# A change to a kernel

A Trainium2 kernel in raw Bass. Each change is traced through the code before it is run; then its result is given, and at the end why.

## The inputs

The reference program's inputs, by name, type and shape:

~~~text
x: float32 [2, 512, 512]
ctx_2048: float32 [2, 1024, 512]
mask_BxS2_bk0: bool [2, 1024]
L0_attn_wq: float32 [512, 2048]
L0_attn_wk: float32 [512, 512]
L0_attn_wv: float32 [512, 128]
L0_attn_wo: float32 [512, 512]
L0_ffn_Wg: float32 [2, 512, 8]
L0_ffn_bg: float32 [2, 8]
L0_ffn_Wup: float32 [6, 512, 256]
L0_ffn_bup: float32 [6, 256]
L0_ffn_Wsw: float32 [6, 256, 256]
L0_ffn_bsw: float32 [6, 256]
L0_ffn_Wdn: float32 [6, 256, 512]
L0_ffn_bdn: float32 [6, 512]
L0_ffn_Wsu: float32 [512, 512]
L0_ffn_bsu: float32 [512]
L0_ffn_Wsa: float32 [256, 256]
L0_ffn_bsa: float32 [256]
L0_ffn_Wsd: float32 [512, 512]
L0_ffn_bsd: float32 [512]
L1_attn_W_Q: float32 [16, 512, 128]
L1_attn_W_K: float32 [16, 512, 128]
L1_attn_W_V: float32 [16, 512, 128]
L1_attn_W_O: float32 [16, 128, 512]
L1_attn_b_Q: float32 [16, 128]
L1_attn_b_K: float32 [16, 128]
L1_attn_b_V: float32 [16, 128]
L1_attn_b_O: float32 [512]
L1_ffn_W1: float32 [7, 512, 512]
L1_ffn_Wg: float32 [7, 512, 512]
L1_ffn_W2: float32 [7, 512, 512]
L1_ffn_Ws1: float32 [512, 512]
L1_ffn_Wsg: float32 [512, 512]
L1_ffn_Ws2: float32 [512, 512]
L1_ffn_gate_w: float32 [512, 7]
L1_ffn_gate_b: float32 [7]
L1_ffn_biases: float32 [7]
~~~

## The kernel

This version passes the check below. Parts that the changes do not touch are left out, as marked.

~~~python
from contextlib import ExitStack
import numpy as np
import concourse.bass as bass
from concourse import mybir
ALU = mybir.AluOpType
ACT = mybir.ActivationFunctionType
AX = mybir.AxisListType
F32 = mybir.dt.float32
F16 = mybir.dt.float16
F32R = mybir.dt.float32r
BF16 = mybir.dt.bfloat16
U8 = mybir.dt.uint8
# ... lines 13 to 15 left out
B, S, D = 2, 512, 512
NT = B * S // P
KD = D // P
QT = S // P
# ... lines 20 to 22 left out
DQK = 128
KVH = 4
REP = H // KVH
DV = D // H
# ... lines 27 to 33 left out
XS = 2.0 ** 5
WS = 2.0 ** 8
PS_ = 2.0 ** 10
# ... lines 37 to 39 left out
def need(engine, sem, value):
    if isinstance(value, int) and value <= 0:
        return
    engine.wait_ge(sem, value)
# ... lines 44 to 52 left out
class Core:
    def __init__(self, nc, ctx, inputs, out):
# ... lines 55 to 60 left out
        self.ident = self.sb(ctx, "ident", [P, P], F32)
# ... lines 62 to 67 left out
        self.values = (nc.dram_tensor("values_hi", [B, CT * P, H * (DV + 1)], F16, kind="Internal").ap(),
                       nc.dram_tensor("values_lo", [B, CT * P, D], F16, kind="Internal").ap())
        self.rows = nc.dram_tensor("rows", [B * S, D], F32, kind="Internal").ap()
# ... lines 71 to 101 left out
class Norm:
    LATE = 3
    def __init__(self, c, ctx, ready, banks, to=None, norm=True, X=None, store=False):
# ... lines 105 to 159 left out
    def low(self, dve, t):
        part = (slice(None), slice(None), slice(t * P, (t + 1) * P))
        dve.wait_ge(self.xt_hi, t + 1)
        self.c.nc.vector.scalar_tensor_tensor(out=self.XTl[part], in0=self.bank(t).rearrange("p (k q) -> p k q", k=KD),
                                              scalar=self.scale, in1=plain(self.XTh[part]), op0=ALU.mult,
                                              op1=ALU.subtract).then_inc(self.xt_lo, 1)
# ... lines 166 to 192 left out
class GateInput:
# ... lines 194 to 201 left out
    def load(self, sp):
        sp.dma_start(self.w32[:], self.wg.rearrange("(k p) n -> p k n", p=P)).then_inc(self.arrived, 16)
        sp.dma_start(self.bb[:], self.bias.partition_broadcast(P)).then_inc(self.arrived, 16)
    def split(self, dve):
# ... lines 206 to 208 left out
        self.c.nc.vector.tensor_tensor(self.wl[:], self.w32[:], plain(self.wh[:]), ALU.subtract).then_inc(self.parts, 1)
class Gate:
# ... lines 211 to 214 left out
        self.XTh, self.XTl, _ = c.wide
# ... lines 216 to 233 left out
        of = self.inputs[r]
# ... lines 235 to 256 left out
    def choose(self, dve, r):
# ... lines 258 to 274 left out
        v.tensor_tensor(E[:], G[:], over_e(m), ALU.subtract).then_inc(self.shifted, 1)
# ... lines 276 to 286 left out
class RouterInput:
# ... lines 288 to 294 left out
        self.before32, self.before, self.ones = sb("before32", [P, P + NT + 1]), sb("before", [P, P], BF16), sb("ones", [P, P], BF16)
        self.arrived = ctx.enter_context(c.nc.semaphore("route_arrived"))
        self.parts = ctx.enter_context(c.nc.semaphore("route_parts"))
    def load(self, sp):
        c = self.c
        sp.dma_start(self.w32[:], self.wg.rearrange("(k p) n -> p k n", p=P)).then_inc(self.arrived, 16)
        sp.dma_start(self.bb[:], self.bias.partition_broadcast(P)).then_inc(self.arrived, 16)
        sp.dma_start(self.sel_b[:], self.selection.partition_broadcast(P)).then_inc(self.arrived, 16)
        sp.dma_start(self.below[:], c.inp["c_below"].partition_broadcast(P)).then_inc(self.arrived, 16)
        sp.dma_start(self.small[:], c.inp["c_small"].partition_broadcast(P)).then_inc(self.arrived, 16)
        sp.dma_start(self.before32[:], c.inp["c_before"]).then_inc(self.arrived, 16)
    def split(self, dve):
# ... lines 307 to 310 left out
        nc.vector.scalar_tensor_tensor(out=self.wl[:], in0=self.w32[:], scalar=WS, in1=self.wh[:],
                                       op0=ALU.mult, op1=ALU.subtract).then_inc(self.parts, 1)
        nc.vector.tensor_copy(self.before[:], self.before32[:, 0:P]).then_inc(self.parts, 1)
        nc.vector.memset(self.ones[:], 1.0).then_inc(self.parts, 1)
class Router:
# ... lines 316 to 323 left out
        self.c, self.of = c, of
        self.wh, self.wl, self.bb, self.sel_b, self.below = of.wh, of.wl, of.bb, of.sel_b, of.below
        self.small, self.before, self.ones = of.small, of.before, of.ones
# ... lines 327 to 334 left out
        self.slot, self.order = sb("slot", [P, NT, n]), sb("order", [P, NT, n])
# ... lines 336 to 353 left out
        self.tokens, self.to = sb("tokens", [P, TILES], U32), sb("to", [P, TILES], U32)
# ... lines 355 to 359 left out
        self.ring, self.due = sb("ring", [1, TILES], I32), sb("due", [1, TILES], I32)
# ... lines 361 to 429 left out
    def select(self, dve):
# ... lines 431 to 433 left out
        over = lambda a: a[:].unsqueeze(2).broadcast_to([P, NT, n])
# ... lines 435 to 441 left out
        v.tensor_tensor(E[:], G[:], over(m), ALU.subtract).then_inc(self.shifted, 1)
# ... lines 443 to 529 left out
    def weigh(self, dve):
        v, n, E, m = self.c.nc.vector, self.Q, self.E, self.m
        link = lambda i: self.link(dve, i)
        over = lambda a: a[:].unsqueeze(2).broadcast_to([P, NT, n])
# ... lines 534 to 547 left out
        v.tensor_tensor(low, self.share[:], high, ALU.subtract).then_inc(self.weighed, 1)
# ... lines 549 to 552 left out
class SharedFront:
# ... lines 554 to 563 left out
    def load(self, sp, i, stack):
        sp.dma_start(self.staged(stack).rearrange("p (k n) -> p k n", k=KD),
                     self.dram[i][NE - 1].rearrange("(k p) n -> p k n", p=P)).then_inc(self.arrived[i], 16)
# ... lines 567 to 571 left out
    def split_lo(self, dve, i, stack):
        dve.wait_ge(self.hi, i + 1)
        self.c.nc.vector.scalar_tensor_tensor(out=self.part(2 * i + 1), in0=self.staged(stack), scalar=WS, in1=self.part(2 * i),
                                              op0=ALU.mult, op1=ALU.subtract).then_inc(self.ready, 1)
def phase_ffn1(c, W, gate, shared, **end):
# ... lines 577 to 580 left out
    with ExitStack() as ctx:
# ... lines 582 to 619 left out
        def _(sp):
            for w in w_in:
                sp.sem_inc(w, 16)
            for n in range(2, LOADS):
                if n == 3:
                    sp.dma_start(c.rows.rearrange("(t p) d -> p t d", p=P), c.X[:]).then_inc(rows_stored, 16)
# ... lines 626 to 830 left out
        def _(dve):
            def split_lo(n):
# ... lines 833 to 835 left out
                nc.vector.scalar_tensor_tensor(out=flat(WB[:, slot, 2 * i + 1]), in0=flat(st[:, n % 2]), scalar=WS,
                                               in1=flat(WB[:, slot, 2 * i]), op0=ALU.mult, op1=ALU.subtract).then_inc(w_ready, 1)
# ... lines 838 to 843 left out
            def shared_low(b, m):
                dve.wait_ge(gh_done, before_shared(b * KD + m) + 1)
                nc.vector.tensor_tensor(Gl[:, m, :], g32[:], Gh[:, m, :], ALU.subtract).then_inc(gl_done, 1)
            def x_low(j):
                dve.wait_ge(x_hi, j + 1)
                nc.vector.scalar_tensor_tensor(out=tl[:, j % 2], in0=c.PS[:, XTU, :].rearrange("p (k q) -> p k q", k=KD),
                                               scalar=XS, in1=th[:, j % 2], op0=ALU.mult, op1=ALU.subtract).then_inc(x_lo, 1)
            def g_low(j):
                part = (slice(None), slice(None), slice((j % 2) * P, (j % 2 + 1) * P))
                dve.wait_ge(gh_done, KD + j + 1)
                nc.vector.tensor_tensor(Gl[part], c.PS[:, TG, :].rearrange("p (k q) -> p k q", k=KD), Gh[part],
                                        ALU.subtract).then_inc(gl_done, 1)
# ... lines 856 to 905 left out
class ExpertWeights:
# ... lines 907 to 927 left out
    def load(self, sp, n, e):
        for i in range(3):
            need(sp, self.w_lo, self.CH * (n - 1) + self.LAST[i])
            src = (self.dram[i][e].rearrange("(k p) n -> p k n", p=P) if isinstance(e, int) else
                   self.dram[i][bass.ds(e, 1)].rearrange("e (k p) n -> p (e k) n", p=P))
            sp.dma_start(self.stage[i][:], src).then_inc(self.w_in[i], 16)
# ... lines 934 to 940 left out
    def split_lo(self, pool, n, q):
        for ch in range(self.CH):
            pool.wait_ge(self.w_hi, self.CH * n + ch + 1)
            self.c.nc.gpsimd.tensor_tensor(self.piece(self.low[q], ch), self.piece(self.stage, ch),
                                           plain(self.piece(self.high[q], ch)), ALU.subtract).then_inc(self.w_lo, 1)
def phase_ffn0(c, W, weights, gates, Y, front, **end):
    nc = c.nc
    XTh, XTl, _ = c.wide
# ... lines 949 to 952 left out
    N = ROUNDS * NE
    BR = 72
    with ExitStack() as ctx:
# ... lines 956 to 1018 left out
        def _(pool):
            def body(n, q, more):
                for m in (0, 2):
                    pool.wait_ge(g_hi, UP * n + m + 1)
                    nc.gpsimd.tensor_tensor(at(Gl, m), g32[:, m, :], plain(at(Gh, m)), ALU.subtract).then_inc(g_lo, 1)
# ... lines 1024 to 1044 left out
        def _(pe):
# ... lines 1046 to 1051 left out
            def up(n, q, ms):
                pe.wait_ge(w_lo, CH * n + LAST[0])
                for m in ms:
                    b, mt = divmod(m, M0)
# ... lines 1056 to 1062 left out
            def second(n, q):
                pe.wait_ge(w_lo, CH * n + LAST[1])
                for m in range(UP):
                    b, mt = divmod(m, M0)
# ... lines 1067 to 1219 left out
        def _(dve):
            def split_bias():
# ... lines 1222 to 1224 left out
                nc.vector.tensor_tensor(bd[64:BR], bd32[64:BR], plain(bd[64:BR]), ALU.subtract).then_inc(bd_lo, 1)
            def h_part(n, m):
                dve.wait_ge(h_hi, UP * n + m + 1)
                nc.vector.tensor_tensor(at(Hl, m), h32[:, m, :], plain(at(Hh, m)), ALU.subtract).then_inc(h_lo, 1)
            def turned_w(r):
                dve.wait_ge(wt_hi, 2 * (r + 1))
                nc.vector.tensor_tensor(WT[32:32 + NE].rearrange("e t p -> e (t p)"),
                                        c.PS[0:NE, 4:6, :].rearrange("e a b -> e (a b)"),
                                        plain(WT[0:NE]).rearrange("e t p -> e (t p)"), ALU.subtract).then_inc(wt_lo, 1)
            def g_parts(n):
                for m in range(UP):
# ... lines 1236 to 1240 left out
                    if m % 2 == 1:
                        dve.wait_ge(g_hi, k + 1)
                        nc.vector.tensor_tensor(at(Gl, m), g32[:, m, :], plain(at(Gh, m)),
                                                ALU.subtract).then_inc(g_lo_dve, 1)
# ... lines 1245 to 1309 left out
class Attn1Front:
    GH = 4
# ... lines 1312 to 1328 left out
    def load(self, sp, g, i):
        for h in range(self.GH):
            cols = slice(h * DQK, (h + 1) * DQK)
            head = self.dram[i][self.GH * g + h] if isinstance(g, int) else self.dram[i][bass.ds(self.GH * g + h, 1)]
            if i < 3:
                pat = "(k p) e -> p k e" if isinstance(g, int) else "o (k p) e -> p (o k) e"
                sp.dma_start(self.stage[i][:, :, cols], head.rearrange(pat, p=P)).then_inc(self.w_in[i], 16)
            else:
                pat = "e d -> e d" if isinstance(g, int) else "o e d -> e (o d)"
                sp.dma_start(self.stage[i][:, h, :], head.rearrange(pat)).then_inc(self.w_in[i], 16)
# ... lines 1339 to 1342 left out
    def weight_hi(self, dve, g, i):
        dve.wait_ge(self.w_in[i], 16 * self.GH * (g + 1))
        self.c.nc.vector.tensor_scalar(self.high[i][:], self.stage[i][:], WS, None, ALU.mult).then_inc(self.w_hi, 1)
    def weight_hi_act(self, act, i):
        act.wait_ge(self.w_in[i], 16 * self.GH)
        act.wait_ge(self.w_hi, i)
        self.c.nc.scalar.activation(self.high[i][:], self.stage[i][:], ACT.Copy, scale=WS).then_inc(self.w_hi, 1)
    def weight_lo(self, dve, g, i):
        dve.wait_ge(self.w_hi, 4 * g + i + 1)
        flat = lambda a: a[:].rearrange("p k n -> p (k n)")
        self.c.nc.vector.scalar_tensor_tensor(out=flat(self.low[i]), in0=flat(self.stage[i]), scalar=WS, in1=flat(self.high[i]),
                                              op0=ALU.mult, op1=ALU.subtract).then_inc(self.w_lo, 1)
# ... lines 1355 to 1363 left out
    def v_low(self, dve, g, t, bank):
        dve.wait_ge(self.v_hi, NT * g + t + 1)
        self.c.nc.vector.scalar_tensor_tensor(out=self.Vl[:, t, :], in0=self.c.PS[:, bank, :], scalar=1.0 / WS,
                                              in1=self.Vh[:, t, :], op0=ALU.mult, op1=ALU.subtract).then_inc(self.v_lo, 1)
class Cross1Front:
    GS = 4
    R = 3 * DV
    MS = 32.0
    def __init__(self, c, ctx):
# ... lines 1373 to 1376 left out
        KS, QS, Vh, Vl, self.tri, self.triT = Region(c, c.nc.sbuf_usable_end // 32 * 32 - size, size).place(names)
        self.KS, self.QS, self.Vh, self.Vl = [KS], [QS], [Vh], [Vl]
        sem = lambda name: ctx.enter_context(c.nc.semaphore(f"cross1_{name}"))
        self.stack_in = [sem(f"stack{g}_in") for g in range(B * H // self.GS)]
        self.values_in = [sem(f"values{b}_in") for b in range(B)]
    def load_keys(self, sp, g):
        b, h4 = divmod(g, H // self.GS)
        for n, part in enumerate((0, 1, 0)):
            src = self.c.ctxT[part][b].rearrange("(k f p) s -> f p k s", f=4, p=DV)[h4]
            sp.dma_start(self.KS[g][n * DV:(n + 1) * DV], src).then_inc(self.stack_in[g], 16)
        sp.dma_start(self.KS[g][self.R:self.R + 2].rearrange("p h s -> p (h s)").bitcast(F32),
                     self.c.inp["c_shift"]).then_inc(self.stack_in[g], 16)
    def load_queries(self, sp, g):
        b, h4 = divmod(g, H // self.GS)
        rows = slice(h4 * DV, (h4 + 1) * DV)
        for n, part in enumerate((self.c.XTh, self.c.XTh, self.c.XTl)):
            sp.dma_start(self.QS[g][n * DV:(n + 1) * DV], part[rows, :, b * S:(b + 1) * S]).then_inc(self.stack_in[g], 16)
    def load_values(self, sp, b):
        for part, to in zip(self.c.values, (self.Vh[b][:].rearrange("p t h e -> p t (h e)"), self.Vl[b][:])):
            sp.dma_start(to, part[b].rearrange("(t p) n -> p t n", p=P)).then_inc(self.values_in[b], 16)
def phase_attn1(c, front, cross, **end):
    nc = c.nc
    GH = 4
    NG = H // GH
    U = GH * B
    EARLY = NT - 2
    SC = 1.0 / float(np.sqrt(DQK)) / (XS * XS)
    FAR = 3.0e38
    with ExitStack() as ctx:
        sb = lambda name, shape, dt: c.sb(ctx, name, shape, dt)
        sem = lambda name: c.sem(ctx, name)
        front.stage.append(sb("stage3", [P, KD, GH * DQK], F32))
        front.high.append(sb("wh3", [P, KD, GH * DQK], F16))
        front.low.append(sb("wl3", [P, KD, GH * DQK], F16))
# ... lines 1411 to 1420 left out
        Zh = sb("Zh", [P, GH, B * S], F16)
        Zl = sb("Zl", [P, GH, B * S], F16)
# ... lines 1423 to 1428 left out
        s_done, max_done = sem("s_done"), sem("max_done")
        exp_done, inv_done, norm_done = sem("exp_done"), sem("inv_done"), sem("norm_done")
        t_done, pt_hi, pt_lo = sem("t_done"), sem("pt_hi"), sem("pt_lo")
        z_done, z_act, z_lo = sem("z_done"), sem("z_act"), sem("z_lo")
# ... lines 1433 to 1436 left out
        def _(sp):
            def load(g):
                for i in range(4):
                    need(sp, w_lo, 4 * (g - 1) + i + 1)
                    front.load(sp, g, i)
            sp.dma_start(bq[:], c.inp["attn1_bT"]).then_inc(bias_in, 16)
            sp.dma_start(causal[:], c.inp["c_causal"]).then_inc(causal_in, 16)
            front.load(sp, 0, 3)
            cross.load_values(sp, 0)
            cross.load_keys(sp, 0)
            with sp.Fori(1, NG) as g:
                load(g)
            sp.wait_ge(norm.xt_lo, QT)
            cross.load_queries(sp, 0)
            norm.store(sp)
        @block.gpsimd
        def _(pool):
            def z_part(g, u, uu):
                hh, b = divmod(uu, B)
                to = slice(b * S, (b + 1) * S)
                pool.wait_ge(z_act, 2 * u + 2)
                nc.gpsimd.tensor_tensor(Zl[:, hh, to], z32[:, uu % 2, :], Zh[:, hh, to], ALU.subtract).then_inc(z_lo, 1)
# ... lines 1459 to 1468 left out
        def _(pe):
            def qk(g, u, uu, j):
                hh, b = divmod(uu, B)
# ... lines 1472 to 1475 left out
                for k in range(KD):
                    w = slice(hh * DQK, (hh + 1) * DQK)
# ... lines 1478 to 1481 left out
            def scores(u, uu, qt):
# ... lines 1483 to 1485 left out
                need(pe, max_done, QT * u + qt - 1)
                w = (qt + 1) * P
                out = c.PS[:, 2 + qt % 2, 0:w]
                tok = slice(qt * P, (qt + 1) * P)
                products(pe, out, (Qh[:, q, 0, tok], Ql[:, q, 0, tok]),
                         (Qh[:, q, 1, 0:w], Ql[:, q, 1, 0:w])).then_inc(s_done, 1)
            def turn(u, half):
                for qt in (2 * half, 2 * half + 1):
                    pe.wait_ge(norm_done, QT * u + qt + 1)
                    need(pe, pt_lo, QT * u + qt - 1)
                    for kt in range(qt + 1):
                        last = pe.transpose(c.PS[:, 4 + qt % 2, kt * P:(kt + 1) * P], Pr[:, qt, kt * P:(kt + 1) * P],
                                            c.ident[:])
                    last.then_inc(t_done, 1)
            def values(u, uu):
                hh, b = divmod(uu, B)
# ... lines 1502 to 1504 left out
                for kt in range(KD):
                    v = slice(hh * DQK, (hh + 1) * DQK)
                    last = products(pe, c.PS[:, 6 + q, kt * P:S], (Vh[:, b * QT + kt, v], Vl[:, b * QT + kt, v]),
                                    (PTh[:, q, kt, kt * P:S], PTl[:, q, kt, kt * P:S]),
                                    start=(kt == 0), stop=(kt == KD - 1))
                last.then_inc(z_done, 1)
# ... lines 1511 to 1517 stand in the diff
                    pe.wait_ge(qk_act, 4 * U * (g + 1))
                else:
# ... lines 1520 to 1525 stand in the diff
                if isinstance(g, int) and g == NG - 1 and t >= 3:
                    if t == 3:
                        pe.wait_ge(max_done, QT * U * NG)
                    norm.pe_step(pe, t - 1)
            def v_tile(g, t):
                if t < 2:
# ... lines 1532 to 1584 left out
        def _(act):
            def head_bias(i, g, hh):
                return bq[:, i, GH * g + hh:GH * g + hh + 1] if isinstance(g, int) else bq[:, i, bass.ds(GH * g + hh, 1)]
# ... lines 1588 to 1597 left out
            def z_out(g, u, uu):
                hh, b = divmod(uu, B)
                act.wait_ge(z_done, u + 1)
                need(act, z_lo, u - 1)
# ... lines 1602 to 1604 left out
                nc.scalar.activation(z32[:, uu % 2, :], c.PS[:, 6 + uu % 2, :], ACT.Identity,
                                     bias=head_bias(2, g, hh), scale=1.0 / PS_).then_inc(z_act, 1)
                nc.scalar.activation(Zh[:, hh, b * S:(b + 1) * S], c.PS[:, 6 + uu % 2, :], ACT.Identity,
                                     bias=head_bias(2, g, hh), scale=1.0 / PS_).then_inc(z_act, 1)
# ... lines 1609 to 1612 left out
            def exp(u, uu, qt):
                i = (uu % 2) * QT + qt
                w = (qt + 1) * P
                act.wait_ge(max_done, QT * u + qt + 1)
                nc.scalar.activation(Pr[:, qt, 0:w], Pr[:, qt, 0:w], ACT.Exp, bias=nbias[:, i:i + 1],
                                     scale=-1.0, accum_out=rsum[:, i:i + 1]).then_inc(exp_done, 1)
            def turned(u, uu, qt):
# ... lines 1620 to 1622 left out
                nc.scalar.activation(PTh[:, uu % 2, 0:qt + 1, qt * P:(qt + 1) * P],
                                     c.PS[:, 4 + qt % 2, 0:(qt + 1) * P].rearrange("p (k q) -> p k q", q=P),
                                     ACT.Copy, scale=PS_).then_inc(pt_hi, 1)
# ... lines 1626 to 1659 left out
        def _(dve):
            def qk_lo_part(u, uu, j):
                q = uu % 2
                dve.wait_ge(qk_act, 4 * u + 2 * j + 2)
                nc.vector.tensor_tensor(Ql[:, q, j, :], q32[:, q, j, :], Qh[:, q, j, :], ALU.subtract).then_inc(qk_lo, 1)
# ... lines 1665 to 1693 left out
            def maximum(u, uu, qt):
# ... lines 1695 to 1700 left out
                nc.vector.tensor_tensor_reduce(out=Pr[:, qt, 0:w], in0=c.PS[:, 2 + qt % 2, 0:w], in1=causal[:, S - w:S],
                                               scale=-SC, scalar=FAR, op0=ALU.add, op1=ALU.min,
                                               accum_out=nbias[:, i:i + 1]).then_inc(max_done, 1)
            def turned(u, uu, qt):
                dve.wait_ge(pt_hi, QT * u + qt + 1)
                part = (slice(None), uu % 2, slice(0, qt + 1), slice(qt * P, (qt + 1) * P))
                nc.vector.scalar_tensor_tensor(
                    out=PTl[part], in0=c.PS[:, 4 + qt % 2, 0:(qt + 1) * P].rearrange("p (k q) -> p k q", q=P),
                    scalar=PS_, in1=PTh[part], op0=ALU.mult, op1=ALU.subtract).then_inc(pt_lo, 1)
# ... lines 1710 to 1755 left out
            nc.vector.tensor_copy(cross.triT[:], front.triT32[:]).then_inc(const_done, 1)
            nc.vector.tensor_copy(cross.tri[:], front.tri32[:]).then_inc(const_done, 1)
# ... lines 1758 to 1762 left out
class Cross0Front:
    PIECES = 4
    W = S2 // PIECES
    def __init__(self, c, ctx):
# ... lines 1767 to 1773 left out
        self.piece_in, self.m_in = [sem(f"piece{q}_in") for q in range(2)], sem("m_in")
        self.ct_hi, self.ct_lo, self.m_done = sem("ct_hi"), sem("ct_lo"), sem("m_done")
    def load(self, sp, i):
        b, n = divmod(i, self.PIECES)
        need(sp, self.ct_lo, KD * (i - 1))
        src = self.c.inp["ctxT"][b][:, n * self.W:(n + 1) * self.W].rearrange("(k p) s -> p k s", p=P)
        sp.dma_start(self.stage[i % 2][:], src).then_inc(self.piece_in[i % 2], 16)
    def load_mask(self, sp):
        sp.dma_start(self.m32[:], self.c.inp["mask"].partition_broadcast(P)).then_inc(self.m_in, 16)
    def part(self, parts, i, k):
        b, n = divmod(i, self.PIECES)
        rows = slice(None) if k is None else slice(k, k + 1)
        return parts[b][:, rows, n * self.W:(n + 1) * self.W], self.stage[i % 2][:, rows, :]
    def split_hi(self, act, i, k=None):
        act.wait_ge(self.piece_in[i % 2], 16 * (i // 2 + 1))
        high, stage = self.part(self.high, i, k)
        self.c.nc.scalar.activation(high, stage, ACT.Copy, scale=XS).then_inc(self.ct_hi, KD if k is None else 1)
    def split_lo(self, dve, i, k=None):
        dve.wait_ge(self.ct_hi, KD * (i + 1) if k is None else KD * i + k + 1)
        high, _ = self.part(self.high, i, k)
        low, stage = self.part(self.low, i, k)
        self.c.nc.vector.scalar_tensor_tensor(out=low, in0=stage, scalar=XS, in1=high, op0=ALU.mult,
                                              op1=ALU.subtract).then_inc(self.ct_lo, KD if k is None else 1)
    def mask_row(self, dve, b):
        dve.wait_ge(self.m_in, 16)
# ... lines 1799 to 1802 left out
def phase_attn0(c, after, **end):
    nc = c.nc
    U = REP * B
    N = KVH * U
    SC = 1.0 / float(np.sqrt(DQK)) / (XS * XS)
# ... lines 1808 to 1842 left out
        b, hh = divmod(tl, REP + 1)
        return g, b, hh
    with ExitStack() as ctx:
# ... lines 1846 to 1873 left out
        s_done, max_done, exp_done = sem("s_done"), sem("max_done"), sem("exp_done")
# ... lines 1875 to 1893 left out
        def _(sp):
            def load(g):
                need(sp, w_lo, (REP + 1) * g)
                sp.dma_start(wk32[:], c.inp["attn0_wk"][g].rearrange("(k p) n -> p k n", p=P)).then_inc(wk_in, 16)
                sp.dma_start(wq32[:], c.inp["attn0_wq"][g].rearrange("(k p) n -> p k n", p=P)).then_inc(wq_in, 16)
# ... lines 1899 to 1910 left out
            sp.dma_start(c.ident[:], c.inp["c_ident"]).then_inc(ident_in, 16)
# ... lines 1912 to 1927 left out
        def _(pool):
# ... lines 1929 to 1936 left out
            def low(n):
# ... lines 1938 to 1941 left out
                nc.gpsimd.tensor_tensor(lo, r32[:, n % 2, :], hi, ALU.subtract).then_inc(r_lo, 1)
# ... lines 1943 to 1952 left out
        def _(pe):
# ... lines 1954 to 1996 left out
            def turn_z(t):
# ... lines 1998 to 2000 left out
                if t == QT:
                    pe.wait_ge(z_out, N)
                    pe.wait_ge(max_done, QT * N)
# ... lines 2004 to 2069 left out
        def _(act):
# ... lines 2071 to 2081 left out
            def exp(u, qt):
                i = (u % 2) * QT + qt
                w = SP0[qt]
                act.wait_ge(max_done, QT * u + qt + 1)
                nc.scalar.activation(Pr[:, u % 2, qt, 0:w], Pr[:, u % 2, qt, 0:w], ACT.Exp, bias=nbias[:, i:i + 1],
                                     scale=-1.0).then_inc(exp_done, 1)
            def turned(u, j):
# ... lines 2089 to 2092 left out
                nc.scalar.activation(PTh[:, u % 2, first:last], c.PS[:, 4 + (NTU * u + j) % 2, 0:last - first],
                                     ACT.Copy, scale=PS_).then_inc(pt_hi, 1)
# ... lines 2095 to 2154 left out
        def _(dve):
# ... lines 2156 to 2161 left out
            def weights_low(g, hh):
                src = wk32[:] if hh == 0 else wq32[:, :, (hh - 1) * DQK:hh * DQK]
                dve.wait_ge(w_hi, (REP + 1) * g + hh + 1)
                nc.vector.scalar_tensor_tensor(out=wl[:, g % 2, hh], in0=src, scalar=WS, in1=wh[:, g % 2, hh],
                                               op0=ALU.mult, op1=ALU.subtract).then_inc(w_lo, 1)
# ... lines 2167 to 2171 left out
            def maximum(u, qt):
# ... lines 2173 to 2176 left out
                nc.vector.tensor_tensor_reduce(out=Pr[:, u % 2, qt, 0:SP0[qt]], in0=score_bank(u, qt)[:, 0:SP0[qt]],
                                               in1=mask[:, part], scale=-SC, scalar=FAR, op0=ALU.add, op1=ALU.min,
                                               accum_out=nbias[:, i:i + 1]).then_inc(max_done, 1)
            def turned(u, j):
                dve.wait_ge(pt_hi, NTU * u + j + 1)
                first, last = turn_columns(j)
                nc.vector.scalar_tensor_tensor(
                    out=PTl[:, u % 2, first:last], in0=c.PS[:, 4 + (NTU * u + j) % 2, 0:last - first], scalar=PS_,
                    in1=PTh[:, u % 2, first:last], op0=ALU.mult, op1=ALU.subtract).then_inc(pt_lo, 1)
# ... lines 2186 to 2197 left out
            def output_weights_low(k):
                dve.wait_ge(wo_hi, k + 1)
                nc.vector.scalar_tensor_tensor(out=wol[:, k, :], in0=wo32[:, k, :], scalar=WS, in1=woh[:, k, :],
                                               op0=ALU.mult, op1=ALU.subtract).then_inc(wo_lo, 1)
# ... lines 2202 to 2204 left out
            def z_part(t):
                part = (slice(None), slice(None), slice(t * P, (t + 1) * P))
                dve.wait_ge(zt_hi, t + 1)
                nc.vector.scalar_tensor_tensor(out=ZTl[part], in0=c.PS[:, z_turn_bank(t), :].rearrange("p (k q) -> p k q", k=KD),
                                               scalar=XS, in1=ZTh[part], op0=ALU.mult, op1=ALU.subtract).then_inc(zt_lo, 1)
            def turned_input(i):
                part = (slice(None), slice(None), slice(i * PIECE, (i + 1) * PIECE))
                dve.wait_ge(x_hi, i + 1)
                nc.vector.scalar_tensor_tensor(out=c.XTl[part], in0=xT[part], scalar=XS, in1=c.XTh[part],
                                               op0=ALU.mult, op1=ALU.subtract).then_inc(x_parts, 1)
            def value_part(t):
                dve.wait_ge(v_hi, t + 1)
                nc.vector.scalar_tensor_tensor(out=Vl[:, t, :, 0:DV],
                                               in0=c.PS[:, 4 + t % 4, 0:KVH * DV].rearrange("p (g e) -> p g e", g=KVH),
                                               scalar=1.0 / WS, in1=Vh[:, t, :, 0:DV], op0=ALU.mult,
                                               op1=ALU.subtract).then_inc(v_lo, 1)
# ... lines 2221 to 2232 left out
            nc.vector.scalar_tensor_tensor(out=wvl[:], in0=wv32[:], scalar=WS, in1=wvh[:],
                                           op0=ALU.mult, op1=ALU.subtract).then_inc(wv_lo, 1)
# ... lines 2235 to 2253 left out
            nc.vector.tensor_copy(c.identb[:], c.ident[:]).then_inc(ident_done, 1)
# ... lines 2255 to 2300 left out
def phase_cross0(c, weights, front, **end):
    nc = c.nc
    SC = 1.0 / float(np.sqrt(D)) / (XS * XS)
    NC = B * CT
    with ExitStack() as ctx:
# ... lines 2306 to 2324 left out
        s_done, max_done, bias_done = sem("s_done"), sem("max_done"), sem("bias_done")
# ... lines 2326 to 2336 left out
        def _(sp):
            tiles = c.inp["ctx"].rearrange("b (t p) d -> p (b t) d", p=P)
            def load(i):
                sp.dma_start(C32[:, 2 * i:2 * i + 2, :], tiles[:, 2 * i:2 * i + 2, :]).then_inc(c_in[i], 16)
# ... lines 2341 to 2376 left out
        def _(pe):
            def scores(t):
# ... lines 2379 to 2382 left out
                for half in range(2):
                    bank = c.PS[:, 2 * (t % 2) + half, :]
                    keys = slice(half * 512, half * 512 + 512)
# ... lines 2386 to 2390 left out
            def turn(t):
                pe.wait_ge(exp_done, t + 1)
                need(pe, pt_lo, t)
                for k in range(CT):
                    last = pe.transpose(c.PS[:, 4 + k // 4, (k % 4) * P:(k % 4 + 1) * P], Pr[:, t % 2, k * P:(k + 1) * P],
                                        c.ident[:])
# ... lines 2397 to 2419 left out
        def _(act):
# ... lines 2421 to 2426 left out
            for t in range(NT):
# ... lines 2428 to 2430 left out
                nc.scalar.activation(Pr[:, q, :], c.PS[:, 2 * q:2 * q + 2, :].rearrange("p a b -> p (a b)"), ACT.Exp,
                                     bias=nbias[:, q:q + 1], scale=SC, accum_out=rsum[:, q:q + 1]).then_inc(exp_done, 1)
# ... lines 2433 to 2436 left out
                nc.scalar.activation(PTh[:, q, :], c.PS[:, 4:6, :].rearrange("p a b -> p (a b)"), ACT.Copy,
                                     scale=PS_).then_inc(pt_hi, 1)
# ... lines 2439 to 2451 left out
        def _(dve):
            def context_low(t):
                dve.wait_ge(c_hi, t + 1)
                nc.vector.scalar_tensor_tensor(out=Cl[:, t, :], in0=C32[:, t, :], scalar=XS, in1=Ch[:, t, :],
                                               op0=ALU.mult, op1=ALU.subtract).then_inc(c_lo, 1)
            def maximum(t):
                q = t % 2
                dve.wait_ge(s_done, t + 1)
                nc.vector.tensor_reduce(nmax[:, q:q + 1], c.PS[:, 2 * q:2 * q + 2, :], AX.XY, ALU.max,
                                        negate=True).then_inc(max_done, 1)
                dve.wait_ge(max_done, t + 1)
                nc.vector.tensor_scalar(nbias[:, q:q + 1], nmax[:, q:q + 1], SC, None, ALU.mult).then_inc(bias_done, 1)
# ... lines 2464 to 2470 left out
            for t in range(NT):
# ... lines 2472 to 2479 left out
                nc.vector.scalar_tensor_tensor(out=PTl[:, q, :], in0=c.PS[:, 4:6, :].rearrange("p a b -> p (a b)"),
                                               scalar=PS_, in1=PTh[:, q, :], op0=ALU.mult, op1=ALU.subtract).then_inc(pt_lo, 1)
# ... lines 2482 to 2484 left out
                if t == 0:
                    nc.vector.tensor_reduce(valid[:], m8, AX.X, ALU.max).then_inc(v_done, 1)
                    dve.wait_ge(v_done, 1)
                    nc.vector.tensor_scalar(valid[:], valid[:], 1.0 / (PS_ * XS), None, ALU.mult).then_inc(v_done, 1)
# ... lines 2489 to 2505 left out
            for t in range(NT):
                norm.low(dve, t)
def phase_cross1(c, cross, shared, **end):
    nc = c.nc
    SC = 1.0 / float(np.sqrt(DV)) / (XS * XS)
    OFF = S2 - S
    K0 = OFF // P
# ... lines 2513 to 2518 stand in the diff
    ON_POOL = (0, 2, 4, 6, 7)
    with ExitStack() as ctx:
        sb = lambda name, shape, dt: c.sb(ctx, name, shape, dt)
        sem = lambda name: c.sem(ctx, name)
        for g in range(1, N // GS):
            cross.KS.append(sb(f"KS{g}", [P, GS, S2], F16))
            cross.QS.append(sb(f"QS{g}", [P, GS, S], F16))
        for b in range(1, B):
            cross.Vh.append(sb(f"Vh{b}", [P, CT, H, DV + 1], F16))
            cross.Vl.append(sb(f"Vl{b}", [P, CT, D], F16))
        KS, QS, Vh, Vl, tri, triT = cross.KS, cross.QS, cross.Vh, cross.Vl, cross.tri, cross.triT
        P32 = sb("P32", [P, SLOTS, S], F32)
        M = sb("M", [P, N // GS, GS, QT], F32)
        mt = sb("mt", [GS * QT, P], F32)
        mh, ml = sb("mh", [GS * QT, P], F16), sb("ml", [GS * QT, P], F16)
# ... lines 2534 to 2536 left out
        s_done, max_done = sem("s_done"), sem("max_done")
        m_turned, m_shift, m_hi, m_lo, m_in = sem("m_turned"), sem("m_shift"), sem("m_hi"), sem("m_lo"), sem("m_in")
# ... lines 2539 to 2544 left out
        def head(n):
            b, i = divmod(n, H)
            return b, i // GS + 4 * (i % GS), n // GS, i % GS
        def wait_lo(engine, n, kt):
            on_pool = kt in ON_POOL
            mine = [k for k in range(CT) if (k in ON_POOL) == on_pool]
            engine.wait_ge(lo_pool if on_pool else lo_dve, len(mine) * n + mine.index(kt) + 1)
        def first_query(kt):
            return max(kt - K0, 0) * P
        def z_bank(n):
# ... lines 2555 to 2563 stand in the diff
            ops.tensor_tensor(PTl[:, (CT * n + kt) % RING, cols], P32[:, (CT * n + kt) % SLOTS, cols], PTh[:, (CT * n + kt) % RING, cols],
# ... lines 2565 to 2585 stand in the diff
                    shared.load(sp, i, KS[1 + i])
            norm.store(sp)
        @block.gpsimd
        def _(pool):
            def add(n):
                b, h, _, _ = head(n)
                pool.wait_ge(z_out, n + 1)
# ... lines 2593 to 2601 left out
        def _(pe):
            def max_tile(n, qt):
                _, _, g, h = head(n)
                i = QT * n + qt
                if qt == 0 and h == 0:
                    pe.wait_ge(cross.stack_in[g], 16 * 7)
                need(pe, max_done, i - 1)
                w = OFF + (qt + 1) * P
                lhs = QS[g][0:R, h, qt * P:(qt + 1) * P]
                pe.matmul(c.PS[:, 2 * (i % 2), :], lhs, KS[g][0:R, h, 0:512], start=True, stop=True)
                pe.matmul(c.PS[:, 2 * (i % 2) + 1, 0:w - 512], lhs, KS[g][0:R, h, 512:w], start=True, stop=False,
# ... lines 2613 to 2627 stand in the diff
                last = pe.matmul(bank[:, q0:S], KS[g][0:R + 2, h, kt * P:(kt + 1) * P], QS[g][0:R + 2, h, q0:S],
                                 start=True, stop=(kt < K0), skip_group_check=True)
                if kt >= K0:
                    last = pe.matmul(bank[:, q0:q0 + P], c.identb[:], triT[:], start=False, stop=True,
                                     skip_group_check=True)
                last.then_inc(e_done, 1)
            def value_tile(n, kt):
                b, h, _, _ = head(n)
                wait_lo(pe, n, kt)
                if kt == 0:
# ... lines 2638 to 2644 stand in the diff
                    pe.matmul(z_bank(n)[:, qt, :], PTh[:, slot, q], hi, start=(kt == 0 and qt == 0), stop=False,
                              skip_group_check=True)
                    pe.matmul(z_bank(n)[:, qt, 0:DV], PTh[:, slot, q], lo, start=False, stop=False,
                              skip_group_check=True)
# ... lines 2649 to 2669 stand in the diff
        @block.scalar
        def _(act):
            for n in range(N):
                for kt in range(CT):
                    i = CT * n + kt
                    cols = slice(first_query(kt), S)
                    act.wait_ge(e_done, i + 1)
                    if i >= SLOTS:
                        wait_lo(act, *divmod(i - SLOTS, CT))
                    need(act, z_done, i + 1 - RING)
                    nc.scalar.activation(P32[:, i % SLOTS, cols], c.PS[:, 4 + i % 2, cols], ACT.Exp, scale=SC)
                    nc.scalar.activation(PTh[:, i % RING, cols], c.PS[:, 4 + i % 2, cols], ACT.Exp,
                                         scale=SC).then_inc(exp_done, 1)
# ... lines 2683 to 2689 left out
                    norm.high(act, t)
        @block.vector
        def _(dve):
            def max_tile(n, qt):
                i = QT * n + qt
                w = OFF + (qt + 1) * P
                dve.wait_ge(s_done, i + 1)
# ... lines 2697 to 2711 stand in the diff
                nc.vector.reciprocal(rinv[:, n % 2].unsqueeze(2), z_bank(n)[:, :, DV:ZW]).then_inc(inv_done, 1)
# ... lines 2713 to 2722 stand in the diff
                    i, lo = divmod(n - (N - 5), 2)
                    if n == N - 5:
                        dve.wait_ge(z_done, CT * H)
                    (shared.split_lo if lo else shared.split_hi)(dve, i, KS[1 + i])
# ... lines 2727 to 2738 stand in the diff
                    for t in range(QT):
                        norm.factors(dve, t)
            for t in range(QT):
                norm.low(dve, t)
            for t in range(QT, NT):
                norm.moments(dve, t)
                if t > QT:
# ... lines 2746 to 2749 left out
def mixture_and_attention(c, W, context, cross):
    with ExitStack() as ctx:
# ... lines 2752 to 2754 left out
        phase_cross0(c, weights, context, to=c.wide)
# ... lines 2756 to 2759 left out
        phase_attn1(c, front, cross)
def decoder(nc, inputs, out, phases):
    ctx = ExitStack()
    with ctx:
# ... lines 2764 to 2768 left out
        context, cross = Cross0Front(c, ctx), Cross1Front(c, ctx)
        for p in phases:
            p(c, W, context, cross)
PHASES = [
    lambda c, W, context, cross: phase_attn0(c, context),
    mixture_and_attention,
    lambda c, W, context, cross: phase_cross1(c, cross, c.shared),
    lambda c, W, context, cross: phase_ffn1(c, W, c.route, c.shared, store=True),
]
def constants():
# ... lines 2779 to 2784 left out
    out = {
# ... lines 2786 to 2792 left out
        "c_shift": np.full((2, Cross1Front.GS * S2), -Cross1Front.MS, np.float16).view(np.float32),
# ... lines 2794 to 2833 left out
def kernel(**inputs):
# ... lines 2835 to 2838 left out
    dram = {
        k: nc.dram_tensor(f"in_{k}", a.shape, mybir.dt.from_np(a.dtype), kind="ExternalInput").ap()
# ... lines 2841 to 2846 left out
~~~

## The check

Each version is built for the chip and then run in the instruction-level simulator with its race detector on. The run must end, and the outputs must be finite and agree with the reference within bounds. A version can fail by a data race, a semaphore race, a deadlock, NaN or inf, wrong values, a read of memory that it has not written, or a refusal by the build. The simulator fills memory that was never written with NaN and refuses most reads of bytes that still belong to an earlier tile.

## Change 1, to the kernel above

~~~diff
--- before.py
+++ after.py
@@ -1511,7 +1511,7 @@
             def output(g, t):
                 if t == 0:
                     pe.wait_ge(w_lo, 4 * g + 4)
-                    pe.wait_ge(z_lo, U * g + U - 1)
+                    pe.wait_ge(z_lo, U * g + U - 3)
                 if t == QT:
                     pe.wait_ge(z_lo, U * (g + 1))
                 if t < 2:
@@ -1520,6 +1520,8 @@
                     pe.wait_ge(added, NT * g + t - 1)
                 tok = slice(t * P, (t + 1) * P)
                 for hh in range(GH):
+                    if t == 0 and hh == GH - 1:
+                        pe.wait_ge(z_lo, U * g + U - 1)
                     last = products(pe, c.PS[:, t % 2, :], (Zh[:, hh, tok], Zl[:, hh, tok]),
                                     (wh[3][:, hh, :], wl[3][:, hh, :]), start=(hh == 0), stop=(hh == GH - 1))
                 last.then_inc(o_done, 1)
@@ -2513,6 +2515,9 @@
     GS, R, MS = cross.GS, cross.R, cross.MS
     N = B * H
     LEAD = GS + 2
+    FIRST = GS // 2
+    UNITS = [(0, 0, FIRST), (0, FIRST, GS)] + [(g, 0, GS) for g in range(1, N // GS)]
+    RAMP = ((0, 1, 2, 3, 4, 5, 6, 7), (0, 1, 3, 4, 5, 7), (0, 1, 3, 5, 7), (1, 3, 4, 5, 7))
     SLOTS = 6
     RING = CT + 5
     ZW = DV + 1
@@ -2555,9 +2560,23 @@
             return c.PS[:, 6 + n % 2, 0:QT * ZW].rearrange("p (q e) -> p q e", q=QT)
         def turned_bank(n):
             return c.PS[0:GS * QT, 6 + n % 2, QT * ZW:QT * ZW + P]
-        def turn_group(n):
+        def turned_in(n):
+            if n == 0:
+                return 1
             m = n + LEAD - 1
-            return m // GS if m % GS == GS - 1 and GS <= m < N else None
+            return m // GS + 1 if m % GS == GS - 1 and GS <= m < N else None
+        def turned_through(n):
+            return 1 + sum(turned_in(i) is not None for i in range(n + 1))
+        def maxima_through(u):
+            g, _, last = UNITS[u]
+            return QT * (GS * g + last)
+        def next_maximum(n, kt):
+            if n < len(RAMP):
+                if kt not in RAMP[n]:
+                    return None
+                m = QT * GS + sum(len(places) for places in RAMP[:n]) + RAMP[n].index(kt)
+                return divmod(m, QT)
+            return (n + LEAD, kt // 2) if kt % 2 == 1 and n + LEAD < N else None
         def low_part(engine, ops, n, kt, done):
             cols = slice(first_query(kt), S)
             engine.wait_ge(exp_done, CT * n + kt + 1)
@@ -2565,21 +2584,27 @@
                                  ALU.subtract).then_inc(done, 1)
         @block.sync
         def _(sp):
-            def shift_rows(g):
-                sp.wait_ge(m_lo, g + 1)
-                sp.dma_start(QS[g][R:R + 1], mh[:]).then_inc(m_in, 16)
-                sp.dma_start(QS[g][R + 1:R + 2], ml[:]).then_inc(m_in, 16)
+            def shift_rows(u):
+                g, j, k = UNITS[u]
+                sp.wait_ge(m_lo, u + 1)
+                sp.dma_start(QS[g][R:R + 1, j:k], mh[0:(k - j) * QT]).then_inc(m_in, 16)
+                sp.dma_start(QS[g][R + 1:R + 2, j:k], ml[0:(k - j) * QT]).then_inc(m_in, 16)
             half = N // GS // B
-            for g in range(1, half):
-                cross.load_queries(sp, g)
-                cross.load_keys(sp, g)
+            def load(groups):
+                for g in groups:
+                    cross.load_queries(sp, g)
+                    cross.load_keys(sp, g)
+            load(range(1, 2))
             shift_rows(0)
-            for g in range(half, N // GS):
-                cross.load_queries(sp, g)
-                cross.load_keys(sp, g)
+            load(range(2, half))
+            shift_rows(1)
+            shift_rows(2)
+            load(range(half, half + 2))
+            shift_rows(3)
+            load(range(half + 2, N // GS))
             cross.load_values(sp, 1)
-            for g in range(1, N // GS):
-                shift_rows(g)
+            for u in range(4, len(UNITS)):
+                shift_rows(u)
                 if g >= N // GS - 2:
                     sp.wait_ge(exp_done, CT * H)
                     i = g - (N // GS - 2)
@@ -2613,15 +2638,17 @@
                           skip_group_check=True)
                 pe.matmul(c.PS[:, 2 * (i % 2) + 1, w - 512 - P:w - 512], c.identb[:], tri[:], start=False, stop=True,
                           skip_group_check=True).then_inc(s_done, 1)
-            def turn_maxima(g, n):
-                pe.wait_ge(max_done, QT * GS * (g + 1))
+            def turn_maxima(u, n):
+                g, j, k = UNITS[u]
+                pe.wait_ge(max_done, maxima_through(u))
+                need(pe, m_shift, u)
                 need(pe, z_out, n - 1)
-                pe.transpose(turned_bank(n), M[:, g].rearrange("p j q -> p (j q)"), c.ident[:]).then_inc(m_turned, 1)
+                pe.transpose(turned_bank(n)[0:(k - j) * QT], M[:, g, j:k].rearrange("p j q -> p (j q)"), c.ident[:]).then_inc(m_turned, 1)
             def exp_tile(n, kt):
                 _, _, g, h = head(n)
                 i = CT * n + kt
-                if kt == 0 and n % GS == 0:
-                    pe.wait_ge(m_in, 32 * (n // GS + 1))
+                if kt == 0 and (g, h) in [unit[0:2] for unit in UNITS]:
+                    pe.wait_ge(m_in, 32 * ([unit[0:2] for unit in UNITS].index((g, h)) + 1))
                 need(pe, exp_done, i - 1)
                 q0 = first_query(kt)
                 bank = c.PS[:, 4 + i % 2, :]
@@ -2638,7 +2665,7 @@
                     if n % H == 0:
                         pe.wait_ge(cross.values_in[b], 32)
                     need(pe, z_out, n - 1)
-                    pe.wait_ge(m_shift, 1 + sum(turn_group(i) is not None for i in range(n + 1)))
+                    pe.wait_ge(m_shift, turned_through(n))
                 hi, lo, slot = Vh[b][:, kt, h, :], Vl[b][:, kt, h * DV:(h + 1) * DV], (CT * n + kt) % RING
                 for qt in range(max(kt - K0, 0), QT):
                     q = slice(qt * P, (qt + 1) * P)
@@ -2649,21 +2676,21 @@
                     last = pe.matmul(z_bank(n)[:, qt, :], PTl[:, slot, q], hi, start=False,
                                      stop=(kt == qt + K0), skip_group_check=True)
                 last.then_inc(z_done, 1)
-            for n in range(LEAD):
+            for n in range(GS):
                 for qt in range(QT):
                     max_tile(n, qt)
-                if n == GS:
+                if n == FIRST:
                     turn_maxima(0, 0)
             for n in range(N + 1):
                 for kt in range(CT):
                     if n < N:
                         exp_tile(n, kt)
-                    if kt % 2 == 1 and n + LEAD < N:
-                        max_tile(n + LEAD, kt // 2)
+                    if next_maximum(n, kt) is not None:
+                        max_tile(*next_maximum(n, kt))
                     if n >= 1:
                         value_tile(n - 1, kt)
-                    if kt == 5 and turn_group(n) is not None:
-                        turn_maxima(turn_group(n), n)
+                    if kt == 5 and turned_in(n) is not None:
+                        turn_maxima(turned_in(n), n)
             if not norm.to_dram:
                 for t in range(NT):
                     norm.turn(pe, t)
@@ -2697,15 +2724,17 @@
                 nc.vector.tensor_reduce(M[:, n // GS, n % GS, qt:qt + 1],
                                         c.PS[:, 2 * (i % 2):2 * (i % 2) + 2, :].rearrange("p a b -> p (a b)")[:, 0:w],
                                         AX.X, ALU.max).then_inc(max_done, 1)
-            def shift_parts(g, n):
-                dve.wait_ge(m_turned, g + 1)
-                nc.vector.tensor_scalar(mt[:], turned_bank(n), 1.0 / MS, -float(np.log(PS_)) / SC / MS,
+            def shift_parts(u, n):
+                _, j, k = UNITS[u]
+                rows = slice(0, (k - j) * QT)
+                dve.wait_ge(m_turned, u + 1)
+                nc.vector.tensor_scalar(mt[rows], turned_bank(n)[rows], 1.0 / MS, -float(np.log(PS_)) / SC / MS,
                                         ALU.mult, ALU.add).then_inc(m_shift, 1)
-                dve.wait_ge(m_shift, g + 1)
-                need(dve, m_in, 32 * g)
-                nc.vector.tensor_copy(mh[:], mt[:]).then_inc(m_hi, 1)
-                dve.wait_ge(m_hi, g + 1)
-                nc.vector.tensor_tensor(ml[:], mt[:], mh[:], ALU.subtract).then_inc(m_lo, 1)
+                dve.wait_ge(m_shift, u + 1)
+                need(dve, m_in, 32 * u)
+                nc.vector.tensor_copy(mh[rows], mt[rows]).then_inc(m_hi, 1)
+                dve.wait_ge(m_hi, u + 1)
+                nc.vector.tensor_tensor(ml[rows], mt[rows], mh[rows], ALU.subtract).then_inc(m_lo, 1)
             def output(n):
                 dve.wait_ge(z_done, CT * (n + 1))
                 need(dve, added, n - 1)
@@ -2713,10 +2742,10 @@
                 dve.wait_ge(inv_done, n + 1)
                 nc.vector.tensor_tensor(z[:, n % 2], z_bank(n)[:, :, 0:DV], rinv[:, n % 2].unsqueeze(2).broadcast_to([P, QT, DV]),
                                         ALU.mult).then_inc(z_out, 1)
-            for n in range(LEAD):
+            for n in range(GS):
                 for qt in range(QT):
                     max_tile(n, qt)
-                if n == GS:
+                if n == FIRST:
                     shift_parts(0, 0)
             for n in range(N + 2):
                 if N - 5 <= n < N - 1:
@@ -2727,12 +2756,12 @@
                 for kt in range(CT):
                     if n < N and kt not in ON_POOL:
                         low_part(dve, nc.vector, n, kt, lo_dve)
-                    if kt % 2 == 1 and n + LEAD < N:
-                        max_tile(n + LEAD, kt // 2)
+                    if next_maximum(n, kt) is not None:
+                        max_tile(*next_maximum(n, kt))
                     if kt == 2 and n >= 2:
                         output(n - 2)
-                    if kt == 6 and turn_group(n) is not None:
-                        shift_parts(turn_group(n), n)
+                    if kt == 6 and turned_in(n) is not None:
+                        shift_parts(turned_in(n), n)
                 if H + 4 <= n < H + 4 + QT:
                     norm.moments(dve, n - H - 4)
                 if n == N:
~~~

### Trace

1. Hunks in order.
- `output` in attn1: the t == 0 wait on `z_lo` drops to U*g+U-3, and a wait for U*g+U-1 is added before hh == GH-1. It touches Zh, Zl and bank t%2.
- cross1 constants: FIRST, UNITS and RAMP are added.
- Helpers: `turn_group` becomes `turned_in`; `turned_through`, `maxima_through` and `next_maximum` are new.
- Sync queue: `shift_rows(u)` writes part rows of QS from mh and ml, loads are reordered, and the last loop runs over u instead of g.
- PE: `turn_maxima(u, n)`, the `m_in` index in `exp_tile`, the `m_shift` count in `value_tile`, a shorter prologue and the ramp.
- DVE: `shift_parts` works on row slices, with the same prologue and ramp.

2. Sizes. `head` uses i // GS + 4 * (i % GS) with GS = 4, and `load_keys` takes f=4, so H = 16, DV = 32, R = 96. N = 32 and N // GS = 8. CT = 8 (two 512-key halves) and QT = 4. UNITS has 9 entries: unit 0 is heads 0-1, unit 1 heads 2-3, and unit u ≥ 2 is group u-1.

3. Attn1: is Zl read before it is written? U = 8 and unit uu = 2*hh + b. For t = 0 only b = 0 columns are read, so hh = 0, 1, 2 read units 0, 2, 4, and the last needs z_lo ≥ 8g+5 = U*g+U-3. hh = 3 reads unit 6 and needs 8g+7, which the new wait gives. `t == QT` still waits for all 8. Zh of a unit precedes its Zl through `pool.wait_ge(z_act, 2 * u + 2)`. The counts are exact.

4. Does the ramp cover every maximum once? Its lengths are 8, 6, 5, 5, total 24. With the prologue's 16 tiles that reaches tile 39, head 9. At n = 4 the steady form starts with head 10. Both PE and DVE call `next_maximum`, so tile order agrees, and `need(pe, max_done, i - 1)` keeps two score bank pairs apart.

5. Are maxima ready when they are turned? Unit 0 is turned after head 2 is issued and needs 8. Unit 1 at n = 0, kt = 5 needs 16, all from the prologue. Unit 2 (m = 7, n = 2) needs 32: ramp tiles 14 and 15 come at kt 0 and 1 of n = 2, before kt 5. Unit 3 comes at n = 6 and needs head 11, done at n = 5. Unit 8 (m = 31) comes at n = 26. No cycle here.

6. Units 0 and 1 both use `turned_bank(0)`. Can the second transpose overwrite an unread first? `need(pe, m_shift, u)` with u = 1 waits for the DVE read. `value_tile(0)` writes the same bank and waits `turned_through(0)` = 2, so the second read is also done. mh and ml are reused behind `need(dve, m_in, 32 * u)`, which also keeps one unit's 32 increments apart from the next.

7. Shift rows: unit 0 writes `QS[0][96:97, 0:2]` from mh[0:8], which is 8*128 = 1024 elements against 2*512. Unit 1 writes heads 2-3, while PE reads heads 0-1 until head 2 waits for 64. Heads 4, 8, 12 wait for 96, 128, 160, as the unit index gives. The early loads of groups 2-3 precede shift 1; group 2's first maximum falls at n = 2, so nothing there circles.

8. Sync queue tail: who gives `g` its value? The new lines are `for u in range(4, len(UNITS)):`, `shift_rows(u)`, then the unchanged `if g >= N // GS - 2:` and `i = g - (N // GS - 2)`. The old loop bound g inside `_`; the new one does not. The g of `shift_rows` and the g of `load` are locals of those functions, and the one in UNITS belongs to a comprehension. So `g` falls to phase_cross1's own `for g in range(1, N // GS):`, left at 7. The build raises no name error.

9. First trip, u = 4: shift rows of group 3 go out, g = 7 ≥ 6 holds, `sp.wait_ge(exp_done, CT * H)` waits for 128, i = 1, and `shared.load(sp, i, KS[1 + i])` writes KS[2] and adds 16 to arrived[1]. Exponentials to 128 need only units 0-4, already issued, so this wait passes.

10. Second trip, u = 5: `m_lo` ≥ 6 comes from unit 5 (m = 19), turned at n = 14, normally reached before head 15's exponentials end. The 128 wait is already met, i is 1 again, and KS[2] is written again with the same bytes in view. Nothing between waits on arrived[1]. Trips u = 6, 7, 8 repeat it. The Trainium skill's DMA page says two DMAs on one queue are not ordered in their writes, and waiting on the completion semaphore orders them. These are full-range writes of the same KS[2] bytes with no such wait: a write-write race in five copies.

11. Second consequence: i = 0 is never loaded, so arrived[0] stays at 0. DVE at n = 27 calls `shared.split_hi(dve, 0, KS[1])`. The body of `split_hi` is left out; if it waits on arrived[0], DVE stops for ever, else it splits old key bits into wrong weights. Either way this is met at n = 27, long after the second load near n = 16.

12. Could u = 8's load also collide with the split reads of KS[2] at n = 29 and 30? Nothing orders them, yet that lies behind step 11.

13. Weighing: the maxima and shift pipeline closes. The stale `g` is the fault: it issues five unordered writes of KS[2] and starves stack 0. The overlapping writes come first in time and rest wholly on printed lines; a hang on arrived[0] is the near alternative, should same-queue copies count as ordered. The forecast is a data race on KS[2].

Verdict before the run: it fails with a data race (chance of passing: 3 in 100).

### Result

The version failed with a data race.

~~~text
RaceCondition: Single-core race (core 0)
WRITE(KS2_357) without proper synchronization with prior op WRITE(KS2_357) that updates shared_w1_in to 16, but this WRITE only waited on shared_w1_in >= 0. Both are SDMA packets (numbered per (queue, engine) ring, over the whole run, in the order their producers registered them): prior is packets on HWDGE queue of SP (qSPDynamicHW) engines 0,1,2,3,4,5,6,7,8,9,10,11,12,13,14,15 (#247 on engine 0); current is packets on HWDGE queue of SP (qSPDynamicHW) engines 0,1,2,3,4,5,6,7,8,9,10,11,12,13,14,15 (#250 on engine 0): same ring (engine 0), but no packet from #247 up to (not including) #250 carri [cut]
Prior Instruction I-15300 :  SP DMACopy wait:S[exp_done_388]>=128 out=[dt.float32@KS2_357_set:[[2048, 128], [512, 4], [1, 512]]] in=[dt.float32@in_ffn1_Wg_set+1835008:[[512, 128], [65536, 4], [1, 512]]] queue=qSPDynamicHW mode=Copy oob_is_err=True cce_op=AluOpType.bypass single_packet=False ant_dge_precooked=True  update:S[shared_w1_in]+=16
Current Instruction I-15305 :  SP DMACopy wait:S[exp_done_388]>=128 out=[dt.float32@KS2_357_set:[[2048, 128], [512, 4], [1, 512]]] in=[dt.float32@in_ffn1_Wg_set+1835008:[[512, 128], [65536, 4], [1, 512]]] queue=qSPDynamicHW mode=Copy oob_is_err=True cce_op=AluOpType.bypass single_packet=False ant_dge_precooked=True  update:S[shared_w1_in]+=16
~~~

## Trying a fix

Step 8 found it. The message's two `KS2_357` writes, I-15300 and I-15305, both waiting for `exp_done` 128 and adding to `shared_w1_in`, are `shared.load` with i = 1 from the stale `g`. The tail needs `g` bound from each unit.

~~~diff
--- before.py
+++ after.py
@@ -2605,4 +2605,5 @@
             cross.load_values(sp, 1)
             for u in range(4, len(UNITS)):
+                g = UNITS[u][0]
                 shift_rows(u)
                 if g >= N // GS - 2:
~~~

Units 4 to 8 give g = 3 to 7, so only units 7 and 8 load, once each, with i = 0 into KS[1] and i = 1 into KS[2]. Both stacks arrive after 128 exponentials, as in the passing kernel, and stack 0 is issued after unit 7, turned at n = 22, before its split at n = 27. No count or space changes. The remaining risk is a second fault in the ramp or the reordered loads, whose recounted waits close. Chance of passing: 90 in 100.

The patched version passed the check.

The pass confirms the cure: `g` again follows each unit's group, so each stack loads once, and nothing the change set out to do is given up. It runs the ramp, the half-group units and the reordered loads only together, and the earlier `z_lo` wait in attn1 was not tested alone. The patched version was not run on a chip. The printed lines show no other place that reads a stale `g`.

## Why change 1 failed

The deciding rule, from the Trainium skill's DMA page: one queue does not order the writes of two DMAs; a wait on the first one's completion does. Before the change the loop itself bound `g`, so the test held on two trips with different targets, KS[1] and KS[2].

A chip would be harmed (not run). The pair reported writes equal bytes, but `shared.load` for stack 0 never runs, so `split_hi` either waits for ever or splits old keys, depending on its left-out body.

The trace in hindsight. Steps 8 to 10 decided it and hold. The result settles step 13's doubt whether same-queue copies count as ordered: a write after an earlier write does not, even within one ring.

Steps 11 and 12 rest in part on the left-out `split_hi` body, and no run shows the hang, the wrong weights or the late collision with the split reads. The patched version's pass also supports steps 3 to 7.

To carry over. When a loop variable is renamed, search the rest of the body for the old name and find which outer scope now supplies it; a leftover loop variable in an enclosing Python function raises no error and stays at its last value.
